# A change to a kernel

A Trainium2 kernel in raw Bass. Each change is traced through the code before it is run; then its result is given, and at the end why.

## The inputs

The reference program's inputs, by name, type and shape:

~~~text
x: float32 [64, 64, 256]
ctx_2048: float32 [64, 64, 256]
itok_BxS_0_1023: int32 [64, 64]
mask_BxS2_bk0: bool [64, 64]
L0_ffn_gate_w: float32 [32, 256]
L0_ffn_gate_bias: float32 [32]
L0_ffn_w1: float32 [32, 256, 128]
L0_ffn_w2: float32 [32, 128, 256]
L0_ffn_w3: float32 [32, 256, 128]
L0_ffn_shared_gate: float32 [256, 256]
L0_ffn_shared_up: float32 [256, 256]
L0_ffn_shared_down: float32 [256, 256]
L1_xattn_Wh: float32 [2, 128, 128]
L1_xattn_wg_w: float32 [256, 256]
L1_xattn_wo_w: float32 [256, 256]
L1_xattn_gn_gamma: float32 [256]
L1_xattn_gn_beta: float32 [256]
L1_ffn_in_gamma: float32 [256]
L1_ffn_in_beta: float32 [256]
L1_ffn_agg_w: float32 [256, 256]
L1_ffn_agg_b: float32 [256]
L1_ffn_pn_gamma: float32 [256]
L1_ffn_pn_beta: float32 [256]
L1_ffn_d1_w: float32 [256, 1024]
L1_ffn_d1_b: float32 [1024]
L1_ffn_d2_w: float32 [1024, 256]
L1_ffn_d2_b: float32 [256]
L1_ffn_bc_w: float32 [256, 256]
L1_ffn_bc_b: float32 [256]
L1_ffn_gate_w: float32 [256, 256]
L1_ffn_gate_b: float32 [256]
L1_ffn_out_gamma: float32 [256]
L1_ffn_out_beta: float32 [256]
L2_xattn_W_kvc: float32 [256, 64]
L2_xattn_W_dq: float32 [256, 96]
L2_xattn_W_uq: float32 [96, 2048]
L2_xattn_W_qr: float32 [96, 1024]
L2_xattn_W_uk: float32 [64, 2048]
L2_xattn_W_kr: float32 [64, 64]
L2_xattn_W_uv: float32 [64, 2048]
L2_xattn_W_o: float32 [2048, 256]
L2_ffn_w1: float32 [704, 256]
L2_ffn_w2: float32 [704, 256]
L2_ffn_w3: float32 [256, 704]
L3_xattn_gamma: float32 []
L3_ffn_gate_w: float32 [8, 256]
L3_ffn_w1: float32 [8, 256, 176]
L3_ffn_w2: float32 [8, 176, 256]
L3_ffn_w3: float32 [8, 256, 176]
L3_ffn_sw1: float32 [256, 176]
L3_ffn_sw2: float32 [176, 256]
L3_ffn_sw3: float32 [256, 176]
~~~

## The kernel

This version passes the check below. Parts that the changes do not touch are left out, as marked.

~~~python
from contextlib import ExitStack
import numpy as np
import concourse.bass as bass
from concourse import mybir
ALU = mybir.AluOpType
ACT = mybir.ActivationFunctionType
AX = mybir.AxisListType
F32 = mybir.dt.float32
BF16 = mybir.dt.bfloat16
I32 = mybir.dt.int32
U32 = mybir.dt.uint32
U8 = mybir.dt.uint8
F32R = mybir.dt.float32r
P = 128
B, S, D = 64, 64, 256
N = B * S
NT = N // P
DK = D // P
# ... lines 19 to 30 left out
H3 = 8
DQ3 = S // H3
E3, HID3, TOP3, SCALE3 = 8, 176, 2, 2.5
HH3 = HID3 // 2
BUF3, ROWS3 = 4, 4 * DQ3
BASE3, TOP_ROW3 = (0, P // 2), P // 2 - 2
# ... lines 37 to 51 left out
def settle(eng, passed):
    eng.sem_inc(passed, 1)
# ... lines 54 to 60 left out
CONSTS = {}
# ... lines 62 to 69 left out
    def put(name, v, rows=slice(0, P)):
# ... lines 71 to 82 left out
    gam = (1.0 - 2.0 ** (-5.0 - np.arange(H1, dtype=np.float32))).astype(np.float32)
# ... lines 84 to 91 left out
    low = (np.arange(G0)[None, :] < np.arange(G0)[:, None]).astype(np.float32)
# ... lines 93 to 114 left out
def whole(ap):
    return ap.bitcast(F32)
def at_tile(ap, t):
    return ap[:, bass.ds(t, 1), :].rearrange("p a n -> p (a n)")
# ... lines 119 to 140 left out
def finish_stats(nc, c, ch, cols, shift=None):
# ... lines 142 to 150 left out
        last = nc.tensor.transpose(bank[:, k * P:(k + 1) * P], src[:, k * P:(k + 1) * P], c.ident)
# ... lines 152 to 154 left out
        self.space, self.at = space, 0
    def take(self, rows, a, b):
        part = self.space[0:rows, self.at:self.at + a * b]
        self.at += a * b
        return part.rearrange("p (a b) -> p a b", a=a)
def stage_l0_attention(nc, c):
    with ExitStack() as ctx:
        sb = lambda n, sh, dt=F32: ctx.enter_context(nc.sbuf_tensor(n, sh, dt))
        CTX, LEAD, KR, R, CH = 10, 3, 6, 3, 4
        PER = NT // CH
# ... lines 165 to 173 left out
        k_parts = sb("k_parts_a", [P, KR, 2, D], F32R)
# ... lines 175 to 412 left out
def stage_l0_ffn(nc, c):
    with ExitStack() as ctx:
        sb = lambda n, sh, dt=F32: ctx.enter_context(nc.sbuf_tensor(n, sh, dt))
        NE, LATE, R, GROUP, HALF = NT * E0, NT // 2, 3, 4, NT // 2 * E0
# ... lines 417 to 433 left out
        high = sb("high", [P, NE], BF16); low = sb("low", [P, NE], BF16)
# ... lines 435 to 617 left out
                v.tensor_tensor(c.x[:, t, :], down(t), c.x[:, t, :], ALU.add).then_inc(s["x_done"], 1)
# ... lines 619 to 753 left out
        sb = lambda n, sh, dt=F32: ctx.enter_context(nc.sbuf_tensor(n, sh, dt))
# ... lines 755 to 765 left out
        turned = lambda g: c.bank[2 + g % 2][:, 0:P]
# ... lines 767 to 782 left out
            def gather(g):
                wait(pool, "feat_ready", g + 1 - XG)
                wait(pool, "hid_ready", g + 1 - XG)
                nc.gpsimd.indirect_dma_start(
                    out=xg[:, g % XG, :], out_offset=None, in_=c.xn_rows[:, :],
                    in_offset=bass.IndirectOffsetOnAxis(ap=idx[:, g:g + 1], axis=0),
                ).then_inc(s[gathered[g % XG]], 16)
# ... lines 790 to 855 left out
            def copy(g):
                act.wait_ge(s["turned_ready"], g + 1)
                wait(act, "down_ready", g - 1)
                act.copy(hT[:, g % 2, :], turned(g)).then_inc(s["hT_ready"], 1)
# ... lines 860 to 881 left out
            def finish(g):
                dve.wait_ge(s["down_ready"], g + 1)
                for a in range(2):
                    wait(dve, f"added{a}", 16 * (g + 1 - Y))
                v.tensor_copy(y[:, g % Y, :], out(g)).then_inc(s["y_ready"], 1)
# ... lines 887 to 891 left out
def stage_l1_scores(nc, c):
    with ExitStack() as ctx:
        sb = lambda n, sh, dt=F32: ctx.enter_context(nc.sbuf_tensor(n, sh, dt))
# ... lines 895 to 898 left out
        MR = 2
# ... lines 900 to 909 left out
        PIECES = [(0, 1), (1, 2), (2, WIDE)] + [(WIDE * g, WIDE * g + WIDE) for g in range(1, GR)]
# ... lines 911 to 914 left out
        slot = lambda u: PIECES[u][0] // WIDE % MR
# ... lines 916 to 1076 left out
def stage_l1_mix(nc, c):
    with ExitStack() as ctx:
        sb = lambda n, sh, dt=F32: ctx.enter_context(nc.sbuf_tensor(n, sh, dt))
        PAIRS, RING = NT // 2, 3
# ... lines 1081 to 1088 left out
        cols = lambda p: slice(2 * p, 2 * p + 2)
        mixed = lambda p: c.bank[p % 3]
        turned = lambda p: c.bank[3 + p % 2]
# ... lines 1092 to 1172 left out
        def _(dve):
            ch, sch = Chain(dve, s["mix_chain"]), Chain(dve, s["stat_chain"])
            v = nc.vector
            def stats(p):
                dve.wait_ge(s["mixed_ready"], p + 1)
                for a, t in enumerate(pair(p)):
                    last = v.bn_stats(bn[:, t, :], mixed(p)[:, a * D:(a + 1) * D])
                ch.link(last)
                for t in pair(p):
                    last = v.bn_aggr(mv[:, t, :], bn[:, t, :])
                ch.link(last)
                v.tensor_scalar(ve[:, cols(p)], mv[:, cols(p), 1], GN_EPS, None, ALU.add).then_inc(s["var_ready"], 1)
# ... lines 1185 to 1188 left out
            def add(p):
                dve.wait_ge(s["out_ready"], p + 1)
                both = c.x[:, cols(p), :].rearrange("p t n -> p (t n)")
                v.tensor_tensor(both, out(p)[:, :], both, ALU.add).then_inc(s["x_done"], 1)
# ... lines 1193 to 1206 left out
def stage_l1_think(nc, c):
    with ExitStack() as ctx:
        sb = lambda n, sh, dt=F32: ctx.enter_context(nc.sbuf_tensor(n, sh, dt))
        M = B
# ... lines 1211 to 1237 left out
        group = lambda g: range(WIDE * g, WIDE * g + WIDE)
        feat = lambda t: c.bank[4 + t % 2][:, 0:D]
        lin = lambda t: c.bank[6 + t % 2][:, 0:D]
        SUMS = (6, 7, 0, 1)
        both = lambda p: c.bank[SUMS[p % 4]][:, :]
# ... lines 1243 to 1247 left out
        def _(sp):
            rows = lambda name: sp.dma_start(row[name][:, :], c.d["f1_" + name].broadcast_to([M, D]))
# ... lines 1250 to 1278 left out
            for g in range(GR):
                wait(sp, "gated_ready", WIDE * (g + 1 - TH))
                for b in range(2):
                    rows = c.think_rows[NT * b + WIDE * g:NT * b + WIDE * g + WIDE, :].unsqueeze(0)
# ... lines 1283 to 1287 left out
        def _(pool):
# ... lines 1289 to 1297 left out
            def rstd(g):
                pool.wait_ge(s["var_ready"], g + 1)
                cols = slice(WIDE * g, WIDE * g + WIDE)
# ... lines 1301 to 1446 left out
        def _(dve):
# ... lines 1448 to 1516 left out
            def front(g):
# ... lines 1518 to 1524 left out
                cols = slice(WIDE * g, WIDE * g + WIDE)
                v.tensor_scalar(ve_g[:, cols], mv_g[:, cols, 1], EPS1, None, ALU.add).then_inc(s["var_ready"], 1)
            def middle(g):
                cols = slice(WIDE * g, WIDE * g + WIDE)
# ... lines 1529 to 1555 left out
def stage_l2_attention(nc, c):
    with ExitStack() as ctx:
        sb = lambda n, sh, dt=F32: ctx.enter_context(nc.sbuf_tensor(n, sh, dt))
# ... lines 1559 to 1575 left out
        def heads(n):
# ... lines 1577 to 1701 left out
        def _(act):
# ... lines 1703 to 1724 left out
            def turned(t, j, n):
# ... lines 1726 to 1775 left out
        def _(dve):
# ... lines 1777 to 1794 left out
                v.tensor_reduce(mx[:, j, heads(n)], sc[:, j, heads(n), :], AX.X, ALU.max).then_inc(s["max_ready"], 1)
            def sums(t, j, n):
# ... lines 1797 to 1802 left out
                v.tensor_tensor(at_tile(c.x, t), bank(j, 2)[:, 0:D], at_tile(c.x, t), ALU.add).then_inc(s["x_done"], 1)
            def stats(t):
                dve.wait_ge(s["x_done"], ready(t))
                v.bn_stats(at_tile(c.bn, t), at_tile(c.x, t))
# ... lines 1807 to 1821 left out
            dve.sem_inc(s["stats_done"], 1)
# ... lines 1823 to 1835 left out
def stage_l2_ternary(nc, c):
    with ExitStack() as ctx:
        sb = lambda n, sh, dt=F32: ctx.enter_context(nc.sbuf_tensor(n, sh, dt))
# ... lines 1839 to 1843 left out
        s = open_sems(nc, ctx, "stat_chain p_xq p_high p_low p_keys p_values p_ones p_stored0 p_stored1 p_loaded m_loaded pad_set wgate_ready wup_ready w3_ready xn_ready feat_ready xhigh_ready "
# ... lines 1845 to 1852 left out
        def turned(j, f):
# ... lines 1854 to 1866 left out
        PARTS = 6
        p_stored = ("p_stored0", "p_stored1")
        def part_of(t, lag):
            n, at = divmod(t - PARTS - lag, 4)
            return n if at == 0 and 0 <= n < BUF3 else None
        @block.sync
        def _(sp):
            sp.dma_start(c.gam3[:, :], c.d["gamma3"][:, :]).then_inc(s["m_loaded"], 16)
            sp.dma_start(c.wg3[:, :, :], c.d["g3w"].rearrange("(k p) n -> p k n", p=P)).then_inc(s["m_loaded"], 16)
            for n, name in enumerate(("s3w1", "s3w3")):
                sp.dma_start(c.w13s[:, :, n * HID3:(n + 1) * HID3],
# ... lines 1878 to 1903 stand in the diff
                        "turned_ready down_ready x_done")
            give_credit(pool, s, "hhigh_ready hlow_ready", 2)
            def before():
                nc.gpsimd.tensor_copy(w12[:, 1, :], c.w12[:, 1, :]).then_inc(s["wup_ready"], 1)
                for a in (hhigh, hlow):
                    nc.gpsimd.memset(whole(a[:, :, 5 * P:HW]), 0.0).then_inc(s["pad_set"], 1)
                pool.wait_ge(s["pad_set"], 2)
                pool.wait_ge(s["wup_ready"], 1)
            def x3_low(n):
# ... lines 1913 to 1915 left out
                    pool.wait_ge(s[p_stored[n % 2]], 32 * (n // 2))
                nc.gpsimd.tensor_tensor(parts[:, 1, :], c.xq3[:, n % 2, :], whole(parts[:, 0, :]),
                                        ALU.subtract).then_inc(s["p_low"], 1)
            def fixed_rows(t):
# ... lines 1920 to 1926 stand in the diff
                if t < 2 * BUF3:
                    fixed_rows(t)
                elif t < 2 * BUF3 + 4:
# ... lines 1930 to 1940 stand in the diff
            run(pool, before, step, lambda t, j: None, lambda t, j: None)
        @block.tensor
        def _(pe):
            def features(t, j):
# ... lines 1945 to 1947 left out
            def upward(t, j):
                pe.wait_ge(s["xlow_ready"], ready(t))
                pe.wait_ge(s["x_done"], freed(t))
                chunks = up_chunks(j)
                for n, done in enumerate(("gate_ready", "up_ready")):
                    if t == 0:
                        pe.wait_ge(s[("wgate_ready", "wup_ready")[n]], 1)
                    for k in range(DK):
                        cols = slice(k * P, (k + 1) * P)
                        for part, lhsT in enumerate((xhigh[:, j, cols], xlow[:, j, cols])):
                            for _, hidden, dst in chunks[2 * n:2 * n + 2]:
                                last = nc.tensor.matmul(dst, lhsT, w12[:, n, HID2 * k + hidden.start:HID2 * k + hidden.stop],
                                                        start=(k == 0 and part == 0), stop=(k == DK - 1 and part == 1),
                                                        skip_group_check=True)
# ... lines 1962 to 1967 left out
            def downward(t, j):
                if t == 0:
                    pe.wait_ge(s["w3_ready"], 1)
                for f in range(FT2):
                    if f in (0, 4):
                        pe.wait_ge(s["hlow_ready"], halves(t, f // 4))
                    cols = slice(f * P, (f + 1) * P)
# ... lines 1975 to 1996 left out
        def _(act):
            def feat_copy(t, j):
                act.wait_ge(s["feat_ready"], ready(t))
                act.wait_ge(s["up_ready"], freed(t))
                act.copy(xhigh[:, j, :], feat(j)[:, 0:D]).then_inc(s["xhigh_ready"], 1)
# ... lines 2002 to 2020 left out
            def high(n):
# ... lines 2022 to 2037 left out
        def _(dve):
# ... lines 2039 to 2042 left out
            def x_low(t, j):
                dve.wait_ge(s["xhigh_ready"], ready(t))
                dve.wait_ge(s["up_ready"], freed(t))
                v.tensor_tensor(xlow[:, j, :], feat(j)[:, 0:D], whole(xhigh[:, j, :]), ALU.subtract).then_inc(s["xlow_ready"], 1)
# ... lines 2047 to 2093 left out
            def step_before_last(t, j):
                hidden_low(t, j)
                hidden(t + 1, 1 - j)
                scaled_stats(slice(BUF3, NT - 4))
                add(t, j)
            def last_step(t, j):
# ... lines 2100 to 2137 stand in the diff
            return t * QU + i + 1 + 2 * QU
        def tile_ready(t):
            return t + 1 + BUF
        def wait(eng, sem, count):
            if not (isinstance(count, int) and count <= 0):
                eng.wait_ge(s[sem], count)
# ... lines 2144 to 2150 stand in the diff
            def to(self, ahead):
                return At(self.g + (self.n + ahead) // BUF, (self.n + ahead) % BUF)
            @property
            def t(self):
                return self.g * BUF + self.n
            def exists(self, ahead=0):
                return not isinstance(self.g, int) or 0 <= self.g * BUF + self.n + ahead < NT
# ... lines 2158 to 2165 left out
        def slot(i, r):
            return 4 * (i % 2) + r
        @block.sync
        def _(sp):
            def store(a):
                wait(sp, "low_ready", a.t + 1)
                settle(sp, s["sp_passed"])
                for n in range(2):
                    sp.dma_start(c.q_parts[n, :, bass.ds(a.t * 2 * H3, 2 * H3), :].rearrange("c h l -> h c l"),
                                 whole(parts[:, a.n % 2, n, :])).then_inc(s[stored[a.n % 2]], 16)
# ... lines 2176 to 2189 stand in the diff
                sp.dma_start(vt[:, a.n, :, :], c.d["ctx_cols"][bass.ds(a.t, 1)].rearrange(
                    "a p k n -> p (a k) n")).then_inc(s[vt_loaded[a.n]], 16)
# ... lines 2192 to 2224 stand in the diff
                pool.sem_inc(s[name], 16)
            for name in tile_sems.split():
                pool.sem_inc(s[name], BUF)
            pool.sem_inc(s["used_ready"], 2 * QU)
            for name in ("xq_ready", "high_ready", "low_ready"):
                pool.sem_inc(s[name], AHEAD)
            for n in range(2):
                pool.sem_inc(s[stored[n]], 32 * (AHEAD // 2))
            for n in range(BUF):
                pool.sem_inc(s[qk_loaded[n]], 128)
                pool.sem_inc(s[vt_loaded[n]], 16)
            def values(a):
                pool.wait_ge(s["used_ready"], quad_ready(a.t - 2, 3))
                pool.wait_ge(s[vt_loaded[a.n]], 16 * (a.g + 1))
                settle(pool, s["pool_passed"])
                for lt in range(DK):
                    place = val[:, a.n % 2, :, :, lt, 0:DQ3]
                    diagonal = bass.AP(place.tensor, place.offset, [place.ap[0], [256, QU], [64 + DQ3, QU], [1, DQ3]])
                    last = nc.gpsimd.tensor_copy(diagonal, vt[:, a.n, lt, :].rearrange("p (r i c) -> p r i c", r=QU, i=QU))
                last.then_inc(s["val_ready"], 1)
            def split_max(a):
                pool.wait_ge(s["max_ready"], unit_ready(a.t, 3, 3))
                pool.wait_ge(s["max_turned"], tile_ready(a.t) - BUF)
                settle(pool, s["pool_passed"])
                nc.gpsimd.tensor_copy(mx_high[:, :, :], mx[:, a.n, :, 0, :]).then_inc(s["max_high"], 1)
                pool.wait_ge(s["max_high"], tile_ready(a.t))
                nc.gpsimd.tensor_tensor(mx[:, a.n, :, 1, :], mx[:, a.n, :, 0, :], whole(mx_high[:, :, :]),
                                        ALU.subtract).then_inc(s["max_split"], 1)
            def x_low(a):
                b = a.n % 2
                wait(pool, "high_ready", a.t + 1)
                if a.exists(-2):
                    pool.wait_ge(s[stored[b]], 32 * uses(a))
                settle(pool, s["pool_passed"])
# ... lines 2259 to 2293 stand in the diff
                        last = nc.tensor.matmul(scores(r)[:, qt * D:(qt + 1) * D],
                                                q[base:base + TOP_ROW3, b, at + qt * P:at + qt * P + P],
# ... lines 2296 to 2304 stand in the diff
                nc.tensor.transpose(max_rows, mx[:, a.n, :, :, :].rearrange("p g a n -> p (g a n)"),
                                    c.ident).then_inc(s["max_turned"], 1)
            def turned_pair(a, i, p):
                if i == 0 and p == 0:
                    pe.wait_ge(s[rows_loaded[a.n]], 32 * a.g + 32)
                pe.wait_ge(s["exp_ready"], max(unit_ready(a.t, i, r) - turned_after[r] for r in (2 * p, 2 * p + 1)))
                for lt in range(DK):
                    for r in (2 * p, 2 * p + 1):
                        base, b, at = place(a.n, i, r)
                        used = slice(base, base + TOP_ROW3 + 2)
                        last = nc.tensor.matmul(scoresT(r)[:, lt * D:(lt + 1) * D], k[used, b, at + lt * P:at + lt * P + P],
                                                q[used, b, at:at + D], start=True, stop=True)
                        if lt == DK - 1:
                            last.then_inc(s["turned_ready"], 1)
            def read(a, i, lt):
                if lt == 0:
# ... lines 2321 to 2343 stand in the diff
                            read(a.to(-1), QU - 1, p)
# ... lines 2345 to 2351 stand in the diff
                                        c.ident).then_inc(s["max_turned"], 1)
            run(pe, tile)
            for p in range(2):
                read(At(NT // BUF - 1, BUF - 1), QU - 1, p)
        @block.scalar
        def _(act):
            def rows_copy(a):
                act.wait_ge(s["max_turned"], tile_ready(a.t))
                if a.exists(-BUF):
                    act.wait_ge(s[rows_loaded[a.n]], 32 * a.g)
                act.copy(rows[:, a.n, :], max_rows).then_inc(s["rows_ready"], 1)
            def high(a):
                b = a.n % 2
                wait(act, "xq_ready", a.t + 1)
# ... lines 2366 to 2378 stand in the diff
                nc.scalar.activation(e[:, slot(i, r), :, :].rearrange("p k n -> p (k n)"), scoresT(r)[:, :],
                                     ACT.Exp).then_inc(s["exp_ready"], 1)
            def tile(a):
                for i in range(QU):
                    if i == 2 and a.exists(1):
# ... lines 2384 to 2396 stand in the diff
            def maxima(a, i, r):
                if i == 0 and r == 0:
# ... lines 2399 to 2411 stand in the diff
            def stats(a):
                dve.wait_ge(s["x_done"], tile_ready(a.t))
                v.bn_stats(at_tile(c.bn, a.t), at_tile(c.x, a.t))
            def tile(a):
                for i in range(QU):
# ... lines 2417 to 2427 stand in the diff
                for i in range(QU):
                    for r in range(4):
                        maxima(At(0, n), i, r)
            finish_stats(nc, c, sch, LATE4)
            sch.link(v.tensor_scalar(c.rstd[:, LATE4], c.rstd[:, LATE4], float(np.float32(DQ3) ** np.float32(-0.5)), None,
# ... lines 2433 to 2443 stand in the diff
        GR, PER, RING = NT // WIDE, 3, 5
        FRONT, FIRST = GR * PER, NT - 4
        UNITS = NT + T3
        GOT, SUMS, SPARE = 8, 6, E3 - 1
# ... lines 2448 to 2458 left out
        base = sb("base_3", [P, E3]); area = sb("area_3", [P, E3]); which = sb("which_3", [P, E3]); many = sb("many_3", [P, 1])
# ... lines 2460 to 2477 left out
        turned = lambda u: c.bank[2 + (u % 2 if u > FIRST else 0)][0:HH3, 0:2 * P]
# ... lines 2479 to 2484 left out
        slot = lambda t: t % (RING * WIDE)
# ... lines 2486 to 2496 left out
        def _(sp):
# ... lines 2498 to 2509 left out
            sp.dma_start(empty[:, :, 0:D], pads[:, 0:1, 0:D].broadcast_to([P, SPARE, D])).then_inc(s["spare_out"], 16)
# ... lines 2511 to 2513 left out
            for e in range(E3):
                at = nc.values_load(base_i[0:1, e:e + 1], engines=(mybir.EngineType.SP,), min_val=0, max_val=E3 * AREA3 - P)
# ... lines 2516 to 2520 left out
            for n in range(T3):
                at = nc.values_load(at_row_i[0:1, n:n + 1], engines=(mybir.EngineType.SP,), min_val=0,
# ... lines 2523 to 2572 left out
        def _(pe):
# ... lines 2574 to 2605 left out
            def hidden(u):
                wait(pe, "hid_ready", u - 1)
                if not routed(u):
                    pe.wait_ge(s["feat_copied"], tile(u) + 1)
                    src, w = lambda k: xT3[:, tile(u), k * P:(k + 1) * P], lambda k: c.w13s[:, k, :]
                else:
                    n = u - FIRST
                    pe.wait_ge(s["xT_ready"], n + 1)
                    src = lambda k: xT[:, n % 3, k * P:(k + 1) * P]
# ... lines 2615 to 2674 left out
        def _(act):
# ... lines 2676 to 2687 left out
            def copy(u):
                act.wait_ge(s["turned_ready"], u + 1)
                wait(act, "down_ready", u - 1)
                act.copy(hT[:, u % 2, :], turned(u)).then_inc(s["hT_ready"], 1)
# ... lines 2692 to 2718 left out
        def _(dve):
# ... lines 2720 to 2764 left out
            def tables():
# ... lines 2766 to 2771 left out
                at, step = 0, 1
                while step < E3:
                    v.tensor_copy(ends[:, 1 - at, 0:step], ends[:, at, 0:step])
                    ch.link(v.tensor_tensor(ends[:, 1 - at, step:E3], ends[:, at, step:E3], ends[:, at, 0:E3 - step], ALU.add))
                    at, step = 1 - at, 2 * step
# ... lines 2777 to 2811 left out
            def finish(u):
                dve.wait_ge(s["down_ready"], u + 1)
                if not routed(u):
                    v.tensor_tensor(c.x[:, tile(u), :], out(u), c.x[:, tile(u), :], ALU.add).then_inc(s["out_done"], 1)
                else:
                    n = u - FIRST
                    v.tensor_copy(y[:, n % GOT, :], out(u)).then_inc(s["out_done"], 1)
# ... lines 2819 to 2865 left out
def layers(nc, c):
    with ExitStack() as tern:
        c.w12 = tern.enter_context(nc.sbuf_tensor("w12", [P, 2, DK * HID2], BF16))
        c.w3 = tern.enter_context(nc.sbuf_tensor("w3q", [P, FT2, D], BF16))
        first_layers(nc, c)
        late = lambda n, sh, dt=F32: tern.enter_context(nc.sbuf_tensor(n, sh, dt))
# ... lines 2872 to 2880 stand in the diff
            stage_l3_attention(nc, c)
        stage_l3_moe(nc, c)
def first_layers(nc, c):
    with ExitStack() as keys:
# ... lines 2885 to 2920 left out
def build_program(nc, d):
# ... lines 2922 to 2925 left out
    with ExitStack() as ctx:
        sb = lambda n, sh, dt=F32: ctx.enter_context(nc.sbuf_tensor(n, sh, dt))
        c.bank = [ctx.enter_context(nc.psum_tensor(f"bank{k}", [P, 512], F32)) for k in range(8)]
# ... lines 2929 to 2935 left out
        part = lambda n: c.const[:, CONSTS[n][0]:CONSTS[n][1]]
        c.ident, c.cos, c.sin, c.before, c.iota = (part(n) for n in ("ident", "cos", "sin", "before", "iota"))
        c.moe = [nc.dram_tensor(f"moe_rows{a}", (NX, D), F32, kind="Internal").ap() for a in range(2)]
        c.think_rows = nc.dram_tensor("think_rows", (B, D), F32, kind="Internal").ap()
        c.rows3 = nc.dram_tensor("rows3", (E3 * AREA3 + (E3 - 1) * P, ROW3), F32, kind="Internal").ap()
        c.y3 = nc.dram_tensor("y3", (TOP3 * N + (2 * E3 - 1) * P, D), F32, kind="Internal").ap()
# ... lines 2942 to 2947 stand in the diff
        c.diag, c.blank, c.row_no = part("diag"), part("blank"), part("row")
        layers(nc, c)
def lay_out(inputs):
    f = {k: np.asarray(v) for k, v in inputs.items()}
# ... lines 2952 to 2978 left out
    a.update({
        "wdq": f["L2_xattn_W_dq"],
        "wuqT": f["L2_xattn_W_uq"].reshape(QC, H2, HD2).transpose(2, 1, 0),
        "wukT": f["L2_xattn_W_uk"].reshape(KVC, H2, HD2).transpose(2, 1, 0),
        "wuvT": f["L2_xattn_W_uv"].reshape(KVC, H2, HD2).transpose(2, 1, 0),
# ... lines 2984 to 2990 stand in the diff
    })
    return {k: np.ascontiguousarray(v) for k, v in a.items()}
def kernel(**inputs):
    import concourse.bacc as bacc
# ... lines 2995 to 3003 left out
~~~

## The check

Each version is built for the chip and then run in the instruction-level simulator with its race detector on. The run must end, and the outputs must be finite and agree with the reference within bounds. A version can fail by a data race, a semaphore race, a deadlock, NaN or inf, wrong values, a read of memory that it has not written, or a refusal by the build. The simulator fills memory that was never written with NaN and refuses most reads of bytes that still belong to an earlier tile.

## Change 1, to the kernel above

~~~diff
--- before.py
+++ after.py
@@ -1878,26 +1878,26 @@
                              c.d[name].rearrange("(k p) n -> p k n", p=P)).then_inc(s["m_loaded"], 16)
             sp.dma_start(c.w2s[:, :, :], c.d["s3w2"].rearrange("(k p) n -> p k n", p=HH3)).then_inc(s["m_loaded"], 16)
             for n in range(BUF3):
-                both = slice(2 * n, 2 * n + 2)
-                for g, base in enumerate(BASE3):
-                    k_rows = head_rows(c.k_parts, n, g)
-                    for m in range(2):
-                        rows = slice(base + 2 * DQ3 * m, base + 2 * DQ3 * (m + 1))
-                        sp.dma_start(whole(c.k3[rows, both, :]), k_rows).then_inc(s["p_loaded"], 16)
+                for b, base in enumerate(BASE3):
+                    k_rows = batch_rows(c.k_parts, n, b).unsqueeze(0)
+                    sp.dma_start(whole(c.k3[base:base + ROWS3, n, :]),
+                                 k_rows.broadcast_to([2, 2 * DQ3, H3 * D])).then_inc(s["p_loaded"], 16)
                 sp.dma_start(c.vt3[:, n, :, :], c.d["ctx_cols"][n]).then_inc(s["p_loaded"], 16)
             for n in range(BUF3):
-                both, cols = slice(2 * n, 2 * n + 2), slice(2 * n * H3, 2 * n * H3 + 2 * H3)
+                cols = slice(2 * n * H3, 2 * n * H3 + 2 * H3)
                 sp.wait_ge(s["p_low"], n + 1)
                 for m in range(2):
                     sp.dma_start(c.q_parts[m, :, cols, :].rearrange("c h l -> h c l"),
                                  whole(c.parts3[:, n % 2, m, :])).then_inc(s[p_stored[n % 2]], 16)
                 sp.wait_ge(s[p_stored[n % 2]], 32 * (n // 2) + 32)
-                for g, base in enumerate(BASE3):
-                    for b in range(2):
-                        sp.dma_start(whole(c.q3[base:base + ROWS3, 2 * n + b, :]),
-                                     copied_rows(c.q_parts, n, g, b)).then_inc(s["p_loaded"], 16)
+                for b, base in enumerate(BASE3):
+                    q_rows = batch_rows(c.q_parts, n, b).unsqueeze(1)
+                    sp.dma_start(whole(c.q3[base:base + ROWS3, n, :]),
+                                 q_rows.broadcast_to([2 * DQ3, 2, H3 * D])).then_inc(s["p_loaded"], 16)
+            sp.wait_ge(s["p_ones"], 5)
+            sp.dma_start(c.rec_rows.rearrange("n a r l -> (n a r) l"), c.rec3[0:64, 0, 0, :]).then_inc(s["p_loaded"], 16)
             sp.wait_ge(s["m_loaded"], 80)
-            sp.wait_ge(s["p_loaded"], 144 * BUF3)
+            sp.wait_ge(s["p_loaded"], 80 * BUF3 + 16)
         @block.gpsimd
         def _(pool):
             give_credit(pool, s, "xn_ready feat_ready xhigh_ready xlow_ready gate_ready up_ready sig_ready h_ready "
@@ -1920,7 +1920,8 @@
                 for n, (a, value) in enumerate(((c.k3, 1.0), (c.q3, 0.0))):
                     for m, base in enumerate(BASE3):
                         at = slice(base + ROWS3, base + 2 * ROWS3)
-                        nc.gpsimd.memset(whole(a[at, t, :]), value).then_inc(s["p_keys"], 1)
+                        nc.gpsimd.memset(whole(a[at, t // 2, t % 2 * (H3 // 2 * D):(t % 2 + 1) * (H3 // 2 * D)]),
+                                         value).then_inc(s["p_keys"], 1)
                         pool.wait_ge(s["p_keys"], 4 * t + 2 * n + m + 1)
             def step(t, j):
                 pool.wait_ge(s["xlow_ready"], ready(t))
@@ -1930,11 +1931,12 @@
                     r = t - 2 * BUF3
                     nc.gpsimd.memset(c.val3[:, :, r, :, :, :], 0.0).then_inc(s["p_values"], 1)
                 elif t == 2 * BUF3 + 4:
+                    nc.gpsimd.memset(c.rec3[:, :, :, :], 0.0).then_inc(s["p_ones"], 1)
+                    pool.wait_ge(s["p_ones"], 1)
                     pool.wait_ge(s["p_values"], 4)
-                    for n in range(2):
-                        for i in range(4):
-                            sums = 8 * ((i + 2) % 4)
-                            nc.gpsimd.memset(c.val3[:, n, :, i, :, sums:sums + 8], 1.0).then_inc(s["p_ones"], 1)
+                    for i in range(4):
+                        sums = DQ3 * (i ^ 1)
+                        nc.gpsimd.memset(c.val3[:, :, :, i, :, sums:sums + 1], 1.0).then_inc(s["p_ones"], 1)
                 n = part_of(t, 1)
                 if n is not None:
                     x3_low(n)
@@ -2100,38 +2102,37 @@
                 hidden_low(t, j)
                 add(t, j)
             run(dve, before, step, step_before_last, last_step)
-def head_rows(ap, both, g):
-    return ap[:, :, 2 * H3 * both:2 * H3 * both + 2 * H3, :].rearrange("a c (b g h) l -> g (a c) b (h l)", b=2, g=2)[g]
-def copied_rows(ap, both, g, b):
-    return head_rows(ap, both, g)[:, b, :].unsqueeze(1).broadcast_to([2 * DQ3, 2, H3 // 2 * D])
+def batch_rows(ap, t, b):
+    heads = (2 * t + b) * H3
+    return ap[:, :, bass.ds(heads, H3), :].rearrange("a c h l -> (a c) (h l)")
 def stage_l3_attention(nc, c):
     with ExitStack() as ctx:
         sb = lambda n, sh, dt=F32: ctx.enter_context(nc.sbuf_tensor(n, sh, dt))
         R = ROWS3
         BUF, LEAD, QU = BUF3, 2, 4
         NP1, NE, AHEAD = 4, 8, 4
-        q, k, vt, val, gam = c.q3, c.k3, c.vt3, c.val3, c.gam3
+        q, k, vt, val, gam, rec = c.q3, c.k3, c.vt3, c.val3, c.gam3, c.rec3
         xq, parts = c.xq3, c.parts3
         mx = sb("mx_3", [P, BUF, 2, 2, 2 * H3]); mx_high = sb("mx_high_3", [P, 2, 2 * H3], F32R)
         rows = sb("rows_3", [8 * H3, BUF, P], F32R)
         e = sb("e_3", [P, NE, DK, D])
-        nd = sb("nd_3", [P, 2, 2, D]); merged = sb("merged_3", [P, 2, 2, D]); rec = sb("rec_3", [P, D]); on = sb("on_3", [P, D])
+        nd = sb("nd_3", [P, BUF, 2, D]); den = sb("den_3", [P, 2, 32]); inv = sb("inv_3", [P, 2, 32]); on = sb("on_3", [P, 2, D])
+        den_loaded, rec_stored, rec_loaded = ([f"{name}{n}" for n in range(2)] for name in ("den_loaded", "rec_stored", "rec_loaded"))
         vt_loaded = [f"vt_loaded{n}" for n in range(BUF)]
         stored = [f"q_stored{n}" for n in range(2)]
         qk_loaded = [f"qk_loaded{n}" for n in range(BUF)]
         rows_loaded = [f"rows_loaded{n}" for n in range(BUF)]
-        all_merged = [f"all_merged{n}" for n in range(2)]
         unit_sems = "scores_ready max_ready turned_ready exp_ready"
-        tile_sems = "max_high max_split max_turned rows_ready val_ready out_copied rec_ready on_ready x_done"
+        tile_sems = "max_high max_split max_turned rows_ready val_ready low_copied high_copied inv_ready on_ready on_added x_done"
         s = open_sems(nc, ctx, "stat_chain pe_passed pool_passed sp_passed act_passed dve_passed used_ready "
                       "xq_ready high_ready low_ready "
-                      + unit_sems + " " + tile_sems + " " + " ".join(qk_loaded + rows_loaded + vt_loaded + stored + all_merged))
+                      + unit_sems + " " + tile_sems + " " + " ".join(qk_loaded + rows_loaded + vt_loaded + stored + den_loaded + rec_stored + rec_loaded))
         block = ctx.enter_context(nc.Block())
         scores = lambda r: c.bank[r % NP1]
         turned_bank, turned_after = (4, 5, 7, 4), (1, 4, 4, 3)
         scoresT = lambda r: c.bank[turned_bank[r]]
         readout = c.bank[6]
-        max_rows = c.bank[3][0:8 * H3, 0:P]
+        max_rows = c.bank[7][0:8 * H3, 0:P]
         def unit_ready(t, i, r):
             return t * 16 + 4 * i + r + 1 + 16
         def quad_ready(t, i):
@@ -2144,7 +2145,9 @@
         def uses(a):
             return 2 * a.g + a.n // 2
         def place(t, i, r):
-            return BASE3[r % 2], 2 * (t % BUF) + r // 2, i * D
+            return BASE3[r % 2], t % BUF, (QU * (r // 2) + i) * D
+        def group(r):
+            return 2 * (r % 2) + r // 2
         class At:
             def __init__(self, g, n):
                 self.g, self.n = g, n
@@ -2176,14 +2179,12 @@
             def load(a):
                 sp.wait_ge(s[stored[a.n % 2]], 32 * (uses(a) + 1))
                 settle(sp, s["sp_passed"])
-                both = slice(2 * a.n, 2 * a.n + 2)
-                for g, base in enumerate(BASE3):
-                    for b in range(2):
-                        sp.dma_start(whole(q[base:base + R, 2 * a.n + b, :]),
-                                     copied_rows(c.q_parts, a.t, g, b)).then_inc(s[qk_loaded[a.n]], 16)
-                    for m in range(2):
-                        sp.dma_start(whole(k[base + 2 * DQ3 * m:base + 2 * DQ3 * (m + 1), both, :]),
-                                     head_rows(c.k_parts, a.t, g)).then_inc(s[qk_loaded[a.n]], 16)
+                for b, base in enumerate(BASE3):
+                    q_rows, k_rows = batch_rows(c.q_parts, a.t, b).unsqueeze(1), batch_rows(c.k_parts, a.t, b).unsqueeze(0)
+                    sp.dma_start(whole(q[base:base + R, a.n, :]),
+                                 q_rows.broadcast_to([2 * DQ3, 2, H3 * D])).then_inc(s[qk_loaded[a.n]], 16)
+                    sp.dma_start(whole(k[base:base + R, a.n, :]),
+                                 k_rows.broadcast_to([2, 2 * DQ3, H3 * D])).then_inc(s[qk_loaded[a.n]], 16)
                 if a.exists(-BUF):
                     sp.wait_ge(s["val_ready"], tile_ready(a.t) - BUF)
                     settle(sp, s["sp_passed"])
@@ -2192,33 +2193,57 @@
             def lay_rows(a):
                 sp.wait_ge(s["rows_ready"], tile_ready(a.t))
                 settle(sp, s["sp_passed"])
-                for g, base in enumerate(BASE3):
+                for b, base in enumerate(BASE3):
                     at = slice(base + TOP_ROW3, base + TOP_ROW3 + 2)
-                    sp.dma_start(whole(q[at, 2 * a.n:2 * a.n + 2, :]),
-                                 whole(rows[4 * H3 * g:4 * H3 * g + 4 * H3, a.n, :])).then_inc(s[rows_loaded[a.n]], 16)
-            def merge(a):
+                    sp.dma_start(whole(q[at, a.n, :]),
+                                 whole(rows[4 * H3 * b:4 * H3 * b + 4 * H3, a.n, :])).then_inc(s[rows_loaded[a.n]], 16)
+            def gather(a):
                 b = a.n % 2
-                sp.wait_ge(s["out_copied"], tile_ready(a.t))
-                sp.wait_ge(s["x_done"], tile_ready(a.t) - 2)
+                sp.wait_ge(s["low_copied"], tile_ready(a.t))
+                sp.wait_ge(s["high_copied"], tile_ready(a.t))
+                sp.wait_ge(s["inv_ready"], tile_ready(a.t) - 2)
                 settle(sp, s["sp_passed"])
-                for r in range(4):
-                    low, high = slice(32 * r, 32 * r + 16), slice(32 * r + 16, 32 * r + 32)
-                    for dst, part, src, half_at in ((low, 0, low, 0), (high, 0, high, 1), (low, 1, high, 0), (high, 1, low, 1)):
-                        sp.dma_start(merged[dst, b, part, :], nd[src, b, half_at, :]).then_inc(s[all_merged[b]], 16)
+                for h in range(2):
+                    sp.dma_start(den[64 * h:64 * h + 64, b, :], nd[DQ3 * (1 - h)::2 * DQ3, a.n, h, :]).then_inc(s[den_loaded[b]], 16)
+            def store_inverse(a):
+                b = a.n % 2
+                sp.wait_ge(s["inv_ready"], tile_ready(a.t))
+                if a.exists(-2):
+                    sp.wait_ge(s[rec_loaded[b]], 32 * uses(a))
+                settle(sp, s["sp_passed"])
+                for h in range(2):
+                    sp.dma_start(c.rec_rows[b, h, h::2, :], inv[64 * h:64 * h + 64, b, :]).then_inc(s[rec_stored[b]], 16)
+            def load_inverse(a):
+                b = a.n % 2
+                sp.wait_ge(s[rec_stored[b]], 32 * (uses(a) + 1))
+                sp.wait_ge(s["on_ready"], tile_ready(a.t) - 2)
+                settle(sp, s["sp_passed"])
+                for h in range(2):
+                    sp.dma_start(rec[:, b, h, :], c.rec_rows[b, h, :, :].unsqueeze(1).broadcast_to(
+                        [2 * H3, DQ3, D])).then_inc(s[rec_loaded[b]], 16)
             def tile(a):
-                if a.exists(-1):
-                    merge(a.to(-1))
+                if a.exists(-2):
+                    store_inverse(a.to(-2))
                 if a.exists(1):
                     lay_rows(a.to(1))
                 if a.exists(AHEAD):
                     store(a.to(AHEAD))
+                if a.exists(-2):
+                    load_inverse(a.to(-2))
+                if a.exists(-1):
+                    gather(a.to(-1))
                 if a.exists(BUF):
                     sp.wait_ge(s["turned_ready"], unit_ready(a.t, 3, 3))
                     settle(sp, s["sp_passed"])
                     load(a.to(BUF))
             lay_rows(At(0, 0))
             run(sp, tile)
-            merge(At(NT // BUF - 1, BUF - 1))
+            end = At(NT // BUF - 1, BUF - 1)
+            store_inverse(end.to(-1))
+            gather(end)
+            load_inverse(end.to(-1))
+            store_inverse(end)
+            load_inverse(end)
         @block.gpsimd
         def _(pool):
             for name in unit_sems.split():
@@ -2259,35 +2284,37 @@
                 nc.gpsimd.tensor_tensor(parts[:, b, 1, :], xq[:, b, :], whole(parts[:, b, 0, :]),
                                         ALU.subtract).then_inc(s["low_ready"], 1)
             def finish(a):
-                pool.wait_ge(s["rec_ready"], tile_ready(a.t))
+                b = a.n % 2
+                pool.wait_ge(s[rec_loaded[b]], 32 * (uses(a) + 1))
                 pool.wait_ge(s["x_done"], tile_ready(a.t) - 1)
                 settle(pool, s["pool_passed"])
-                nc.gpsimd.tensor_tensor(on[:, :], merged[:, a.n % 2, 0, :], rec[:, :], ALU.mult).then_inc(s["on_ready"], 1)
+                nc.gpsimd.tensor_tensor(on[:, :, :], nd[:, a.n, :, :], rec[:, b, :, :], ALU.mult).then_inc(s["on_ready"], 1)
                 pool.wait_ge(s["on_ready"], tile_ready(a.t))
-                nc.gpsimd.tensor_tensor(at_tile(c.x, a.t), at_tile(c.x, a.t), on[:, :], ALU.add).then_inc(s["x_done"], 1)
+                nc.gpsimd.tensor_tensor(on[:, 0, :], on[:, 0, :], on[:, 1, :], ALU.add).then_inc(s["on_added"], 1)
+                pool.wait_ge(s["on_added"], tile_ready(a.t))
+                nc.gpsimd.tensor_tensor(at_tile(c.x, a.t), at_tile(c.x, a.t), on[:, 0, :], ALU.add).then_inc(s["x_done"], 1)
             def tile(a):
                 for i in range(QU):
                     for r in range(4):
                         if (i, r) == (0, 1) and a.exists(1):
                             split_max(a.to(1))
+                        if (i, r) == (0, 2) and a.exists(-3):
+                            finish(a.to(-3))
                         if (i, r) == (1, 3) and a.exists(1):
                             values(a.to(1))
-                        if (i, r) == (3, 0) and a.exists(AHEAD):
+                        if (i, r) == (2, 0) and a.exists(AHEAD):
                             x_low(a.to(AHEAD))
-                        if (i, r) == (3, 3) and a.exists(-1):
-                            finish(a.to(-1))
             values(At(0, 0))
             split_max(At(0, 0))
             run(pool, tile)
-            finish(At(NT // BUF - 1, BUF - 1))
+            for n in (3, 2, 1):
+                finish(At(NT // BUF - 1, BUF - n))
         @block.tensor
         def _(pe):
-            def score_pair(a, i, p, turned=None):
+            def score_pair(a, i, p):
                 if i == 0 and p == 0:
                     pe.wait_ge(s[qk_loaded[a.n]], 128 * a.g + 128)
                 pe.wait_ge(s["max_ready"], unit_ready(a.t, i, 2 * p + 1) - NP1)
-                if turned is not None:
-                    pe.wait_ge(s["rows_ready"], tile_ready(turned.t))
                 for qt in range(2):
                     for r in (2 * p, 2 * p + 1):
                         base, b, at = place(a.n, i, r)
@@ -2296,9 +2323,8 @@
                                                 k[base:base + TOP_ROW3, b, at:at + D], start=True, stop=True)
                         if qt == 1:
                             last.then_inc(s["scores_ready"], 1)
-            def turn_max(a):
-                if a.exists(1):
-                    pe.wait_ge(s["max_ready"], unit_ready(a.t + 1, 1, 3))
+            def turn_max(a, freed_at):
+                pe.wait_ge(s["exp_ready"], freed_at)
                 pe.wait_ge(s["max_split"], tile_ready(a.t))
                 pe.wait_ge(s["rows_ready"], tile_ready(a.t) - 1)
                 settle(pe, s["pe_passed"])
@@ -2321,23 +2347,27 @@
                     pe.wait_ge(s["exp_ready"], unit_ready(a.t, i, 3))
                     if i == 0:
                         pe.wait_ge(s["val_ready"], tile_ready(a.t))
-                        pe.wait_ge(s["out_copied"], tile_ready(a.t) - 1)
-                side = slice(i // 2 * D, i // 2 * D + D)
+                    if i < 2:
+                        pe.wait_ge(s[("low_copied", "high_copied")[i]], tile_ready(a.t) - 1)
+                side = slice(i % 2 * D, i % 2 * D + D)
                 for r in range(4):
-                    last = nc.tensor.matmul(readout[32 * r:32 * r + 32, side], val[:, a.n % 2, r, i, lt, :],
-                                            e[:, slot(i, r), lt, :], start=(i % 2 == 0 and lt == 0),
-                                            stop=(i % 2 == 1 and lt == DK - 1), skip_group_check=True)
+                    g = group(r)
+                    last = nc.tensor.matmul(readout[32 * g:32 * g + 32, side], val[:, a.n % 2, g, i, lt, :],
+                                            e[:, slot(i, r), lt, :], start=(i == 0 and lt == 0),
+                                            stop=(i >= 2 and lt == DK - 1), skip_group_check=True)
                 if lt == DK - 1:
                     last.then_inc(s["used_ready"], 1)
             def tile(a):
                 for i in range(QU):
                     turning = i == 2 and a.exists(1)
                     if turning:
-                        turn_max(a.to(1))
+                        turn_max(a.to(1), unit_ready(a.t, 1, 2))
                     for p in range(2):
+                        if turning and p == 1:
+                            pe.wait_ge(s["rows_ready"], tile_ready(a.t + 1))
                         turned_pair(a, i, p)
                         if a.exists(LEAD):
-                            score_pair(a.to(LEAD), i, p, a.to(1) if turning and p == 1 else None)
+                            score_pair(a.to(LEAD), i, p)
                         if i > 0:
                             read(a, i - 1, p)
                         elif a.exists(-1):
@@ -2345,7 +2375,7 @@
             for n in range(LEAD):
                 for i in range(QU):
                     for p in range(2):
-                        score_pair(At(0, n), i, p, At(0, 0) if (n, i, p) == (1, 0, 1) else None)
+                        score_pair(At(0, n), i, p)
                 if n == 0:
                     pe.wait_ge(s["max_split"], tile_ready(0))
                     nc.tensor.transpose(max_rows, mx[:, 0, :, :, :].rearrange("p g a n -> p (g a n)"),
@@ -2366,13 +2396,11 @@
                 if a.exists(-2):
                     act.wait_ge(s[stored[b]], 32 * uses(a))
                 act.copy(parts[:, b, 0, :], xq[:, b, :]).then_inc(s["high_ready"], 1)
-            def out_copy(a):
-                act.wait_ge(s["used_ready"], quad_ready(a.t, 3))
-                if a.exists(-2):
-                    act.wait_ge(s[all_merged[a.n % 2]], 256 * uses(a))
-                for half_at in range(2):
-                    last = act.mul(nd[:, a.n % 2, half_at, :], readout[:, half_at * D:half_at * D + D], gam[:, half_at:half_at + 1])
-                last.then_inc(s["out_copied"], 1)
+            def out_copy(a, h):
+                act.wait_ge(s["used_ready"], quad_ready(a.t, 2 + h))
+                act.wait_ge(s["on_ready"], tile_ready(a.t) - BUF)
+                act.mul(nd[:, a.n, h, :], readout[:, h * D:h * D + D],
+                        gam[:, h:h + 1]).then_inc(s[("low_copied", "high_copied")[h]], 1)
             def exponent(a, i, r):
                 act.wait_ge(s["turned_ready"], unit_ready(a.t, i, r))
                 act.wait_ge(s["used_ready"], quad_ready(a.t, i) - 2)
@@ -2384,13 +2412,16 @@
                         rows_copy(a.to(1))
                     for r in range(4):
                         exponent(a, i, r)
-                        if (i, r) == (1, 0) and a.exists(-1):
-                            out_copy(a.to(-1))
-                        if (i, r) == (2, 3) and a.exists(AHEAD):
+                        if (i, r) == (0, 1) and a.exists(-1):
+                            out_copy(a.to(-1), 0)
+                        if (i, r) == (1, 1) and a.exists(-1):
+                            out_copy(a.to(-1), 1)
+                        if (i, r) == (1, 2) and a.exists(AHEAD):
                             high(a.to(AHEAD))
             rows_copy(At(0, 0))
             run(act, tile)
-            out_copy(At(NT // BUF - 1, BUF - 1))
+            for h in range(2):
+                out_copy(At(NT // BUF - 1, BUF - 1), h)
         @block.vector
         def _(dve):
             v = nc.vector
@@ -2399,13 +2430,15 @@
                     dve.wait_ge(s["max_turned"], tile_ready(a.t) - BUF)
                     dve.wait_ge(s["max_split"], tile_ready(a.t) - BUF)
                 dve.wait_ge(s["scores_ready"], unit_ready(a.t, i, r))
-                at = H3 * (r // 2) + 2 * i
+                at = 2 * (QU * (r // 2) + i)
                 v.tensor_reduce(mx[:, a.n, r % 2, 0, at:at + 2], scores(r)[:, :].rearrange("p (a n) -> p a n", a=2), AX.X,
                                 ALU.max, negate=True).then_inc(s["max_ready"], 1)
             def invert(a):
-                dve.wait_ge(s[all_merged[a.n % 2]], 256 * (uses(a) + 1))
-                dve.wait_ge(s["on_ready"], tile_ready(a.t) - 1)
-                v.reciprocal(rec[:, :], merged[:, a.n % 2, 1, :]).then_inc(s["rec_ready"], 1)
+                b = a.n % 2
+                dve.wait_ge(s[den_loaded[b]], 32 * (uses(a) + 1))
+                if a.exists(-2):
+                    dve.wait_ge(s[rec_stored[b]], 32 * uses(a))
+                v.reciprocal(inv[:, b, :], den[:, b, :]).then_inc(s["inv_ready"], 1)
             def norm(a):
                 wait(dve, "low_ready", a.t - 1)
                 normalize(nc, c, xq[:, a.n % 2, :], a.t).then_inc(s["xq_ready"], 1)
@@ -2417,11 +2450,11 @@
                     for r in range(4):
                         if a.exists(LEAD):
                             maxima(a.to(LEAD), i, r)
-                        if (i, r) == (3, 1) and a.exists(-1):
-                            invert(a.to(-1))
-                        if (i, r) == (0, 2) and a.exists(-2):
-                            stats(a.to(-2))
-                        if (i, r) == (1, 2) and a.exists(AHEAD):
+                        if (i, r) == (1, 1) and a.exists(-2):
+                            invert(a.to(-2))
+                        if (i, r) == (1, 3) and a.exists(-3):
+                            stats(a.to(-3))
+                        if (i, r) == (0, 2) and a.exists(AHEAD):
                             norm(a.to(AHEAD))
             sch = Chain(dve, s["stat_chain"])
             for n in range(LEAD):
@@ -2433,11 +2466,11 @@
                                      ALU.mult))
             run(dve, tile)
             end = At(NT // BUF - 1, BUF - 1)
-            dve.wait_ge(s["rec_ready"], tile_ready(end.t) - 1)
             finish_stats(nc, c, sch, EARLY)
-            invert(end)
-            stats(end.to(-1))
-            stats(end)
+            for n in (2, 1):
+                invert(At(NT // BUF - 1, BUF - n))
+            for n in (3, 2, 1):
+                stats(At(NT // BUF - 1, BUF - n))
 def stage_l3_moe(nc, c):
     with ExitStack() as ctx:
         sb = lambda n, sh, dt=F32: ctx.enter_context(nc.sbuf_tensor(n, sh, dt))
@@ -2872,9 +2905,9 @@
         c.wg3 = late("wg_3", [P, DK, E3]); c.w13s = late("w13_shared", [P, DK, 2 * HID3]); c.w2s = late("w2_shared", [HH3, 2, D])
         with ExitStack() as att:
             l3 = lambda n, sh, dt=F32: att.enter_context(nc.sbuf_tensor(n, sh, dt))
-            c.q3 = l3("q_3", [P, 2 * BUF3, H3 // 2 * D], F32R); c.k3 = l3("k_3", [P, 2 * BUF3, H3 // 2 * D], F32R)
+            c.q3 = l3("q_3", [P, BUF3, H3 * D], F32R); c.k3 = l3("k_3", [P, BUF3, H3 * D], F32R)
             c.vt3 = l3("vt_3", [P, BUF3, DK, P]); c.gam3 = l3("gam_3", [P, 2])
-            c.val3 = l3("val_3", [P, 2, 4, 4, DK, 32])
+            c.val3 = l3("val_3", [P, 2, 4, 4, DK, 32]); c.rec3 = l3("rec_3", [P, 2, 2, D])
             c.xq3 = l3("xq_3", [P, 2, D]); c.parts3 = l3("parts_3", [P, 2, 2, D], F32R)
             stage_l2_ternary(nc, c)
             recycle(nc)
@@ -2942,6 +2975,7 @@
         c.xn_rows = nc.dram_tensor("xn_rows", (NX, D + E0), F32, kind="Internal").ap()
         c.slot_ids = nc.dram_tensor("slot_ids", (2, P, 8), I32, kind="Internal").ap()
         c.q_parts = nc.dram_tensor("q_parts", (2, DQ3, B * H3, D), F32, kind="Internal").ap()
+        c.rec_rows = nc.dram_tensor("rec_rows", (2, 2, 2 * H3, D), F32, kind="Internal").ap()
         c.k_parts = nc.dram_tensor("k_parts", (DQ3, 2, B * H3, D), F32, kind="Internal").ap()
         c.decay, c.lower = part("decay"), part("lower")
         c.cos_one = part("one")
@@ -2984,7 +3018,7 @@
         "wqr": f["L2_xattn_W_qr"].reshape(QC, H2, R2),
         "wo2": f["L2_xattn_W_o"].reshape(H2, HD2, D).transpose(1, 0, 2),
         "t1": f["L2_ffn_w1"].T, "t2": f["L2_ffn_w2"].T, "t3": f["L2_ffn_w3"].T,
-        "gamma3": np.where((np.arange(P)[:, None] // 16 % 2) == np.arange(2)[None, :], f["L3_xattn_gamma"].reshape(1, 1), np.float32(1.0)).astype(np.float32),
+        "gamma3": np.where((np.arange(P)[:, None] // 8 % 2) == np.arange(2)[None, :], f["L3_xattn_gamma"].reshape(1, 1), np.float32(1.0)).astype(np.float32),
         "g3w": f["L3_ffn_gate_w"].T,
         "e3w1": f["L3_ffn_w1"], "e3w2": f["L3_ffn_w2"], "e3w3": f["L3_ffn_w3"],
         "s3w1": f["L3_ffn_sw1"], "s3w2": f["L3_ffn_sw2"], "s3w3": f["L3_ffn_sw3"],
~~~

### Trace

1. The hunks, in order.
- Ternary sync preload: k3/q3 loads become one DMA per base via `batch_rows`. `rec_rows` is initialised from `rec3`, and `p_loaded` is recounted.
- Ternary pool: `fixed_rows` reindexes k3/q3, `rec3` is zeroed, and the ones in `val3` move.
- Attention setup: new `nd`, `den`, `inv`, `on`, semaphores `den_loaded*`, `rec_stored*`, `rec_loaded*`; `max_rows` moves from bank 3 to bank 7.
- `place` and `group`: new mapping of units to batches and heads.
- sync: `load`, `lay_rows`, `gather`, `store_inverse`, `load_inverse`.
- pool: `finish`, with `finish` and `x_low` moved.
- tensor: `score_pair`, `turn_max`, `read`, new halves of bank 6.
- scalar: `out_copy` in two halves.
- vector: `maxima` index, `invert`, `stats`.
- Allocation shapes, DRAM `rec_rows`, and `gamma3` parity 16 to 8.

2. Preload counts. Per n there are two k3 DMAs, one vt3 and two q3, so 5 x 16 = 80. Four n give 320, plus 16 for `rec_rows`, and the wait is `80 * BUF3 + 16` = 336. `p_ones` reaches 1 + 4 = 5, which is what sync waits for, so `rec3` is zeroed before it is read. `rec3[0:64, 0, 0, :]` is 64 x 256 and `rec_rows` is 2 x 2 x 16 = 64 rows. These numbers close.

3. Do the rows of q and k still pair? DQ3 = 8, ROWS3 = 32. The q source [16, 2, 2048] gives row r the index r // 2: part r // 16, channel (r // 2) % 8. The k source [2, 16, 2048] gives index r % 16 with channel (r % 16) // 2 and part r % 2. The channels agree and every pair of parts appears once. Fixed rows cover 32..63 of each base for t = 0..7: slot t // 2, columns 0..1023 or 1024..2047. All 2048 columns are written.

4. Do the max rows match? `at` = 2 * (4 * (r // 2) + i), and the transpose gives row g * 32 + part * 16 + 2 * head + qt. The DMA of [32, 128] into [2, 2048] puts it at column head * 256 + qt * 128, the column that `place` names. `turn_max` waits for exp (t,1,2), which frees bank 7, and PE waits for `rows_ready` before p = 1 writes bank 7 again. That closes.

5. Value layout. The diagonal puts head i at columns 8i..8i+7; ones go to 8 * (i ^ 1): 8, 0, 24, 16. Side i % 2 holds heads 0, 2 or 1, 3. Side 0 has sums on rows 8 and 24, side 1 on rows 0 and 16. `gather` reads `nd[8::16, .., 0]` and `nd[0::16, .., 1]`: 8 x 256 = 64 x 32 elements, the size of its `den` half. `gamma3` scales rows with p // 8 odd in column 0, where the side-0 sums lie, and the even ones in column 1. The zeros of `rec_rows` cancel the sum rows. The start at i = 0, lt = 0 clears the whole bank on each quadrant, as the Trainium skill's PSUM page states, so the side-1 bits are clear at i = 1. Values close.

6. Counts of the new semaphores. `den_loaded[b]` gets 32 per tile and `invert` waits 32 * (uses + 1). For tiles 0, 2, 4 uses is 0, 1, 2. `rec_stored` and `rec_loaded` also get two DMAs, 32, and their waits use 32. `inv_ready`, `on_added`, `low_copied`, `high_copied` start at BUF = 4, and `tile_ready(t)` is t + 5. These agree.

7. Is the readout bank kept to one engine? `out_copy(a, 0)` waits only for `quad_ready(a.t, 2)`, while `read(a, 3, p)` writes side 1 of the same `c.bank[6]`. Later `read(a, 0, p)` waits for `low_copied` only, while ACT may still copy side 1. For tile 0, ACT reaches `out_copy(0, 0)` after exponent (1,0,1), and PE issues `read(0, 3, 0)` after `turned_pair(1, 0, 0)` and `score_pair`. No printed wait orders the two. The bytes are disjoint, but the PSUM page says that two engines in one bank and quadrant at once raise PSUM_COLLISION, even with disjoint columns. This is a possible overlap, dependent on timing.

8. The reused semaphore of `load`: does its count still match? The old body did, for each of two bases, two q DMAs and two k DMAs: 8 x 16 = 128. The new body is
`for b, base in enumerate(BASE3):`
with one q DMA and one k DMA, each `.then_inc(s[qk_loaded[a.n]], 16)`: 4 x 16 = 64. The following vt DMA increments `vt_loaded`, not this one.

9. The other ends are unchanged. The pool credit is `pool.sem_inc(s[qk_loaded[n]], 128)` and the consumer is `pe.wait_ge(s[qk_loaded[a.n]], 128 * a.g + 128)`. Tiles 0..3 have g = 0: wait 128, value 128, passes. Tile 4 is g = 1, n = 0: wait 256. Its load adds 64, so the value is 192.

10. Can a later load supply the rest? The next load into slot 0 is for tile 8, issued in sync's `tile(4)` after `sp.wait_ge(s["turned_ready"], unit_ready(4, 3, 3))`. PE reaches `score_pair` of tile 4 in its tile 2 (LEAD = 2), before any `turned_pair` of tile 4. PE is stopped there, so `turned_ready` never reaches that count and the load is never issued. No other printed increment touches `qk_loaded[0]`. The body of `run` is left out; the g it passes only selects the tile, and the needed rate is 128 per g.

11. Remaining places, briefly. `nd` slot a.n is reused after `on_ready` of tile a - 4, covering its reader in `finish`. The finish adds on Pool each wait for the previous result. `inv` slot b waits for `rec_stored` of two tiles before. `rec` slot b waits for `on_ready` of two tiles before. `on[:, 0, :]` is rewritten only after `x_done` of the previous tile. These close.

12. Two findings stand. The same-bank overlap on bank 6 can come as early as tile 0, but rests on timing and disjoint bytes. The shortfall in `qk_loaded` is certain on every schedule: PE waits for 256 with 192 delivered, sync waits on PE, and the other engines drain behind them. The forecast is a hang at the scores of tile 4, with a bank conflict as the second candidate.

Verdict before the run: it deadlocks (chance of passing: 3 in 100).

### Result

The version failed with a data race.

~~~text
PsumBankConflict: PSUM bank conflict (core 0): Activation READ(bank6) and the earlier PE WRITE(bank6) both use PSUM bank 6, partitions 0-31, and nothing orders them: the earlier instruction is PE instruction #5730 and engine Activation is only synchronized with PE instructions through #5725.
Prior Instruction I-15513 :  PE Matmult wait:S[exp_ready_9]>=32 out=[dt.float32@bank6_set+256:[[512, 32], [1, 256]]] in=[dt.float32@e_3_set+2048:[[4096, 128], [1, 256]], dt.float32@val_3_set+192:[[2048, 128], [1, 32]]] start_tensor_calc=False stop_tensor_calc=False tile_size=(128, 32) tile_position=(0, 0) 
Current Instruction I-19423 : ACT Activation wait:S[on_ready_9]>=1 out=[dt.float32@nd_3_set:[[2048, 128], [1, 256]]] in=[dt.float32@bank6_set:[[512, 128], [1, 256]], 0, dt.float32@gam_3_set:[[2, 128], [1, 1]], 0] func=ActivationFunctionType.Identity  update:S[low_copied_9]++1
~~~

## Trying a fix

Step 7 found this: `low_copied` is ACT's `out_copy(0, 0)`, and PE #5730, waiting `exp_ready` 32, is `read(0, 3, 0)` on columns from 256. Both copies need quad 3 and must precede the next read. Steps 8 to 10's `qk_loaded` count needs 64; the dropped DVE wait likely mattered too.

~~~diff
--- before.py
+++ after.py
@@ -2257,5 +2257,5 @@
                 pool.sem_inc(s[stored[n]], 32 * (AHEAD // 2))
             for n in range(BUF):
-                pool.sem_inc(s[qk_loaded[n]], 128)
+                pool.sem_inc(s[qk_loaded[n]], 64)
                 pool.sem_inc(s[vt_loaded[n]], 16)
             def values(a):
@@ -2314,5 +2314,5 @@
             def score_pair(a, i, p):
                 if i == 0 and p == 0:
-                    pe.wait_ge(s[qk_loaded[a.n]], 128 * a.g + 128)
+                    pe.wait_ge(s[qk_loaded[a.n]], 64 * a.g + 64)
                 pe.wait_ge(s["max_ready"], unit_ready(a.t, i, 2 * p + 1) - NP1)
                 for qt in range(2):
@@ -2348,6 +2348,6 @@
                     if i == 0:
                         pe.wait_ge(s["val_ready"], tile_ready(a.t))
-                    if i < 2:
-                        pe.wait_ge(s[("low_copied", "high_copied")[i]], tile_ready(a.t) - 1)
+                        pe.wait_ge(s["low_copied"], tile_ready(a.t) - 1)
+                        pe.wait_ge(s["high_copied"], tile_ready(a.t) - 1)
                 side = slice(i % 2 * D, i % 2 * D + D)
                 for r in range(4):
@@ -2398,5 +2398,5 @@
                 act.copy(parts[:, b, 0, :], xq[:, b, :]).then_inc(s["high_ready"], 1)
             def out_copy(a, h):
-                act.wait_ge(s["used_ready"], quad_ready(a.t, 2 + h))
+                act.wait_ge(s["used_ready"], quad_ready(a.t, 3))
                 act.wait_ge(s["on_ready"], tile_ready(a.t) - BUF)
                 act.mul(nd[:, a.n, h, :], readout[:, h * D:h * D + D],
@@ -2467,7 +2467,8 @@
             run(dve, tile)
             end = At(NT // BUF - 1, BUF - 1)
+            invert(end.to(-1))
+            dve.wait_ge(s["inv_ready"], tile_ready(end.t) - 1)
             finish_stats(nc, c, sch, EARLY)
-            for n in (2, 1):
-                invert(At(NT // BUF - 1, BUF - n))
+            invert(end)
             for n in (3, 2, 1):
                 stats(At(NT // BUF - 1, BUF - n))
~~~

PE now leaves bank 6 alone from `read(a, 3, 1)` until both copies end. `read(a - 1, 3, 1)` needs only exponent (a, 0, 0), which ACT issues before its first copy, and `read(a, 0, 0)` follows the turned pair that ACT's second copy sits behind, so no cycle forms. The credit and each load are 64, matching the wait. The inverse wait restores an ordering before the early statistics. Left-out lines and new DMA patterns could still hide a fault. Chance of passing: 77 in 100.

The patched version passed the check.

The pass confirms that ordering both copies between quad 3 and the next read cures the conflict; the patched version was not run on a chip. It gives up the split's overlap of copies with quad 3 and the next tile's first read. "needs only exponent (a, 0, 0)" is false: `score_pair` before it also waits for `max_ready`. The `inv_ready` hunk rests on the left-out `finish_stats`, was called likely, and was not tested alone.

## Why change 1 failed

The deciding rule comes from the Trainium skill's PSUM page: engines are kept apart by bank and quadrant, not by bytes. Before the change, ACT's `quad_ready(a.t, 3)` and PE's wait for `out_copied` at i = 0 protected the bank. The page reports an error status and mostly wrong reads when a ScalarE read and a TensorE write overlap in time, disjoint columns included, so a chip would be harmed whenever they overlap.

The trace in hindsight. Step 12 ranked step 7's pair below the hang because it "rests on timing and disjoint bytes". Neither lessens it: the missing order is a fault whatever the timing, and disjoint columns give no shelter. The pair sits at tile 0, while the `qk_loaded` shortage stops PE only at tile 4's scores, so the race is met first.

Steps 8 to 10 stand by the code. No run showed the shortage on its own; the patched version mends both the credit and the wait.

Step 5 has the `gamma3` sense backwards. In column 0 the rows with `p // 8` even get gamma, and those are the side-0 values; the odd rows with the sums get 1.0. The layout still works.

No step visited the removed `dve.wait_ge(s["rec_ready"], tile_ready(end.t) - 1)` before `finish_stats`. The patched version puts a wait for `inv_ready` there, but whether one is needed is not settled by the run.

To carry over. When a change splits the evacuation of one PSUM bank into halves with separate semaphores, check that each half's reader is ordered against every access that another engine makes to the same bank and quadrant, whichever columns it touches. Rank an unordered pair in the first tile above a semaphore shortage that stops only a later tile.
